# A change to a kernel

A Trainium2 kernel in raw Bass. Each change is traced through the code before it is run; then its result is given, and at the end why.

## The inputs

From the reference program:

~~~python
kernel_name = 'mk_gnn_resnorm_d4_gnn_r16_100e24'
~~~

The reference program's inputs, by name, type and shape:

~~~text
x: float32 [6250, 160]
src: int32 [100000]
dst: int32 [100000]
edge_attr_16: float32 [100000, 16]
edge_attr_3: float32 [100000, 3]
edge_attr_4: float32 [100000, 4]
edge_attr_64: float32 [100000, 64]
edge_attr_8: float32 [100000, 8]
node_vec1: float32 [6250, 1]
L0_gnn_ln1_w0: float32 [64]
L0_gnn_ln1_b0: float32 [64]
L0_gnn_ln1_w1: float32 [32]
L0_gnn_ln2_w0: float32 [64]
L0_gnn_ln2_b0: float32 [64]
L0_gnn_ln2_w1: float32 [32]
L0_gnn_msrc_ws: float32 [64, 64]
L0_gnn_msrc_wv: float32 [32, 32]
L0_gnn_mdst_ws: float32 [64, 64]
L0_gnn_mdst_bs: float32 [64]
L0_gnn_mdst_wv: float32 [32, 32]
L0_gnn_rw1: float32 [64, 64]
L0_gnn_rb1: float32 [64]
L0_gnn_rg1: float32 [64]
L0_gnn_rbe1: float32 [64]
L0_gnn_rw2: float32 [64, 64]
L0_gnn_rb2: float32 [64]
L0_gnn_rg2: float32 [64]
L0_gnn_rbe2: float32 [64]
L0_gnn_rw3: float32 [64, 224]
L0_gnn_roff: float32 [224]
L0_gnn_lin_ws: float32 [96, 128]
L0_gnn_lin_bs: float32 [128]
L0_gnn_lin_wv: float32 [128, 32]
L0_gnn_alpha_dot: float32 [8, 8]
L0_gnn_proj_ws: float32 [64, 64]
L0_gnn_proj_bs: float32 [64]
L0_gnn_proj_wv: float32 [32, 32]
L0_gnn_f1_ws: float32 [64, 192]
L0_gnn_f1_bs: float32 [192]
L0_gnn_f1_wv: float32 [32, 64]
L0_gnn_f2_ws: float32 [128, 64]
L0_gnn_f2_bs: float32 [64]
L0_gnn_f2_wv: float32 [64, 32]
L1_gnn_W_skip0: float32 [64, 96]
L1_gnn_W_skip1: float32 [32, 32]
L1_gnn_W_nl0: float32 [64, 64]
L1_gnn_W_nl1: float32 [32, 32]
L1_gnn_W_fc1: float32 [64, 64]
L1_gnn_W_fc2: float32 [64, 224]
L1_gnn_W_out_s: float32 [96, 96]
L1_gnn_W_out_v: float32 [128, 32]
L2_gnn_gamma_s: float32 [64]
L2_gnn_beta_s: float32 [64]
L2_gnn_gamma_v: float32 [32]
L2_gnn_Ws_src: float32 [64, 64]
L2_gnn_Wv_src: float32 [32, 32]
L2_gnn_Ws_dst: float32 [64, 64]
L2_gnn_Wv_dst: float32 [32, 32]
L2_gnn_W_rbf: float32 [16, 224]
L2_gnn_W_alpha: float32 [96, 64]
L2_gnn_alpha_dot: float32 [1, 4, 16]
L2_gnn_Ws_val: float32 [96, 64]
L2_gnn_Wv_val: float32 [128, 32]
L2_gnn_Wg: float32 [64, 32]
L2_gnn_w2_ss: float32 [64]
L2_gnn_w2_sv: float32 [64]
L2_gnn_w2_vs: float32 [32]
L2_gnn_w2_vv0: float32 [32]
L2_gnn_w2_vv1: float32 [32]
L2_gnn_Ws_vlin: float32 [96, 64]
L2_gnn_Wv_vlin: float32 [128, 32]
L2_gnn_Wps: float32 [64, 64]
L2_gnn_Wpv: float32 [32, 32]
L3_gnn_W_sc_s: float32 [64, 64]
L3_gnn_W_sc_v: float32 [32, 32]
L3_gnn_W1_s: float32 [64, 64]
L3_gnn_W1_v: float32 [32, 32]
L3_gnn_W2_s: float32 [96, 64]
L3_gnn_W2_v: float32 [96, 32]
L3_gnn_W3: float32 [96, 1]
L3_gnn_fcW1: float32 [8, 64]
L3_gnn_fcW2: float32 [64, 192]
~~~

## The kernel

This version passes the check below. Parts that the changes do not touch are left out, as marked.

~~~python
from contextlib import ExitStack
import numpy as np
import concourse.bass as bass
from concourse import mybir
F32 = mybir.dt.float32
I32 = mybir.dt.int32
ALU = mybir.AluOpType
ACT = mybir.ActivationFunctionType
AX = mybir.AxisListType
P = 128
N_NODES, N_EDGES = 6250, 100000
C0, C1 = 64, 32
# ... lines 13 to 22 left out
ROWS = NPAD + P
ACC_W = (168, 480, 164, 384)
# ... lines 25 to 37 left out
    def sem(self, name):
        if name not in self.sems:
            self.sems[name] = self.nc.alloc_semaphore(f"{self.tag}_{name}")
        return self.sems[name]
# ... lines 42 to 81 left out
def setup(nc, ctx, D):
    N = Names(nc, ctx, "w")
    W = {}
    loads = []
    def tile(name, shape, *parts, dt=F32):
        W[name] = N.sb(name, shape, dt)
        loads.extend((W[name], region, src) for region, src in parts)
# ... lines 89 to 98 left out
    W["zeros"] = N.sb("zeros", [P, 2400])
# ... lines 100 to 161 left out
    with ExitStack() as inner:
# ... lines 163 to 231 left out
        def _(sp):
# ... lines 233 to 238 left out
            n = sum(clear(sp, W["zeros"], a, ACC_W[0], L.sem("clear")) for a in D["acc"][0])
            sp.wait_ge(L.sem("clear"), 16 * n)
# ... lines 241 to 254 left out
def clear(sp, zeros, acc, width, done):
    per = ROWS // P * width
    flat = acc.rearrange("(p t) c -> p (t c)", p=P)
    n = 0
    for a in range(0, per, zeros.shape[1]):
        b = min(per, a + zeros.shape[1])
        sp.dma_start(flat[:, a:b], zeros[:, 0:b - a]).then_inc(done, 16)
        n += 1
    return n
# ... lines 264 to 296 left out
def pe_linear(nc, pe, i, F, FT, psF, psO, W, w, scalars, ident, S, tag, free_f, free_o, between=None):
# ... lines 298 to 399 left out
def pool_scatter(nc, pool, i, u, j, T, acc, S):
    passed = S.sem("pool_passed")
    wait_apart(pool, S.sem("rows"), i + 1, passed)
    for k in range(TM):
        wait_apart(pool, S.sem("sums"), i * TM + k + 1, passed)
        wait_apart(pool, S.sem(f"added{k}"), i * 16, passed)
        pool.indirect_dma_start(acc[k], bass.IndirectOffsetOnAxis(T["row"][u][:, k:k + 1], 0), T["sums"][u][:, k, :], None,
# ... lines 407 to 412 left out
        sem = S.sem
# ... lines 414 to 616 left out
def softmax_weights(nc, W, D, logits, probs, H, tag, clears):
    with ExitStack() as ctx:
# ... lines 619 to 630 left out
        sem = S.sem
        block = ctx.enter_context(nc.Block())
        @block.sync
        def _(sp):
# ... lines 635 to 637 left out
            n = sum(clear(sp, W["zeros"], a, ACC_W[layer], sem("clear")) for layer in clears for a in D["acc"][layer])
            if n:
                sp.wait_ge(sem("clear"), 16 * n)
# ... lines 641 to 725 left out
def attention_sums(nc, W, D, probs, layer, H, tag):
    HS, HV = C0 // H, C1 // H
    width = CX + H
    acc = D["acc"][layer]
    with ExitStack() as ctx:
# ... lines 731 to 737 left out
        sem = S.sem
# ... lines 739 to 783 left out
        def _(pool):
            def body(i_of):
                if m := i_of(2):
                    pool_scatter(nc, pool, *m, T, acc, S)
# ... lines 788 to 790 left out
def convolution_edges(nc, W, D, layer, gather_by, sum_by, tag):
# ... lines 792 to 795 left out
    acc = D["acc"][layer]
    with ExitStack() as ctx:
# ... lines 798 to 816 left out
        sem = S.sem
# ... lines 818 to 835 left out
        def _(pool):
            def body(i_of):
                if m := i_of(LAST):
                    pool_scatter(nc, pool, *m, T, acc, S)
# ... lines 840 to 934 left out
        sem = S.sem
# ... lines 936 to 1130 left out
class Group:
    def __init__(self, S, n, post, pre, n_tab, H):
# ... lines 1133 to 1142 left out
        if post is not None:
            self.ag = [sb(f"ag{k}", [P, G, ACC_W[post]]) for k in range(TM)]
        if post in (0, 2):
            self.den, self.ratio = sb("den", [P, G, H]), sb("ratio", [P, G, H])
        if post == 0:
            self.th, self.fv = sb("th", [P, G, 64]), sb("fv", [P, G, 192])
            self.sc, self.scT = sb("sc", [P, G, P]), sb("scT", [P, G * P])
            self.fvTa, self.fvTb = sb("fvTa", [P, G * P]), sb("fvTb", [64, G * P])
        if post == 1:
            self.th = sb("th", [P, G, C1])
        if post in (1, 3):
            self.gT = [sb(f"gT{d}", [P if post == 1 else 96, G * P]) for d in range(3)]
            self.aT = sb("aT", [96, G * P])
        if post == 3:
            self.ang, self.whole_t = sb("ang", [P, 2, G]), sb("whole_t", [P, 2, G])
            self.turns_i = sb("turns_i", [P, 2, G], I32)
            self.skip = sb("skip", [P, G, CX])
        if pre is not None:
            self.tab = sb("tab", [P, n_tab, G, CX])
        else:
            self.final = sb("final", [P, G, CX])
def node_phase(nc, W, D, post, pre):
    PI = float(np.pi)
    norms = W["norm"][(pre or 0)] if pre in (0, 1) else None
    stages = []
    def stats(tag):
        stages.extend(tag + n for n in ("mean", "scale_mean", "centre", "square", "sum", "var", "root", "norm"))
    if post is not None:
        stages += ["pair", "sum"]
        if post in (0, 2):
            stages += ["denom", "recip", "ratio", "share"] if post == 0 else ["denom", "recip", "share"]
        if post == 0:
            stages += ["bias", "merged"]
        if post in (1, 3):
            stages += ["turn_s", "move_s", "turn_v", "move_v", "turn_x", "move_x", "product", "product_v"]
        else:
            stages += ["turn_a", "move_a", "product"]
        if post == 0:
            stages += ["residual"]
            stats("ln2_")
            stages += ["turn_n", "move_n", "f1", "attr", "scalars", "gate_t", "gate_v", "gated", "turn_f", "move_f", "f2", "f2_bias",
                       "f2_attr", "both", "whole"]
        if post == 1:
            stages += ["silu", "gate_t", "gate_half", "gated", "whole"]
        if post == 2:
            stages += ["twice", "whole"]
        if post == 3:
            stages += ["angle", "attr", "turns", "turns_i", "turns_f", "reduce", "shift", "shift_gt", "shift_in", "sine", "skip_attr",
                       "conv_attr", "mix_a", "mix_b", "mix_c", "whole"]
        stats("end_")
    if pre is not None:
        if pre in (0, 2):
            stats("pre_")
        stages += ["turn_p", "move_p", "tables", "move_t"]
        if pre == 3:
            stages += ["tab_attr"]
    L = len(stages)
    index = {n: k for k, n in enumerate(stages)}
    SECOND = G * P
    n_tab = {0: 2, 2: 2, 1: 1, 3: 1}[pre] if pre is not None else 1
    used = None if post is None else "turn_a" if post in (0, 2) else "move_v"
    H = ACC_W[post] - CX if post in (0, 2) else 1
    HS, HV = C0 // H, C1 // H
    with ExitStack() as ctx:
        S = Names(nc, ctx, f"n{post}{pre}".replace("None", "x"))
        sem = S.sem
        both = [Group(S, n, post, pre, n_tab, H) for n in range(2)]
        X = lambda B, j: W["x"][:, bass.ds((j * 2 + B.n) * G, G), :]
        NA = lambda B, j: W["na"][:, bass.ds((j * 2 + B.n) * G, G)]
        rows = lambda t, g: t.rearrange("(p t) c -> p t c", p=P)[:, bass.ds(g * G, G), :]
        block = ctx.enter_context(nc.Block())
        def at(eng, name, B, j):
            eng.wait_ge(B.done, j * L + index[name])
        @block.sync
        def _(sp):
            def load(B, j):
                for k in range(TM):
                    sp.dma_start(B.ag[k][:, :, :], rows(D["acc"][post][k][0:NPAD, :], j * 2 + B.n)).then_inc(B.loaded, 16)
            def store(B, j):
                if pre is not None:
                    for n, name in enumerate(("tab_src", "tab_dst")[0:n_tab]):
                        sp.dma_start(rows(D[name], j * 2 + B.n), B.tab[:, n, :, :]).then_inc(B.stored, 16)
                else:
                    sp.dma_start(rows(D["out"], j * 2 + B.n), B.final[:, :, :]).then_inc(B.stored, 16)
# ... lines 1227 to 1234 stand in the diff
                        wait_apart(sp, B.done, (j - 1) * L + index[used], sem("sp_passed"))
                        load(B, j)
                for B in both:
                    wait_apart(sp, B.done, j * L, sem("sp_passed"))
                    store(B, j - 1)
            for B in both:
                sp.wait_ge(B.done, PAIRS * L)
# ... lines 1242 to 1249 stand in the diff
                for tag in ("ln2_", "end_", "pre_"):
                    if tag + "root" in index:
                        for B in both:
                            at(pool, tag + "root", B, j)
                            nc.gpsimd.tensor_tensor(B.st[:, :, :], B.st[:, :, :], W["half"][:, 0:2 * G].rearrange("p (a t) -> p a t", a=2), ALU.pow)\
                                .then_inc(B.done, 1)
                if norms is not None:
                    share = norms[:, bass.ds(j * (ET // PAIRS), ET // PAIRS)]
                    nc.gpsimd.tensor_tensor(share, share, W["half"][:, 0:ET // PAIRS], ALU.pow).then_inc(sem("norms"), 1)
        @block.tensor
        def _(pe):
            ident = W["ident"]
            def turn(src, a, b, to, base=0):
                for t in range(G):
                    last = nc.tensor.transpose(to[0:b - a, base + P * t:base + P * t + P], src[:, t, a:b], ident[:, :])
                return last
            def times(to, a, *pairs):
                for t in range(G):
                    for n, (f, w) in enumerate(pairs):
                        last = nc.tensor.matmul(to[:, t, a:a + w.shape[1]], f[:, P * t:P * t + P], w, start=(n == 0), stop=(n == len(pairs) - 1),
                                                skip_group_check=True)
                return last
            def at(eng, name, B, j):
                wait_apart(eng, B.done, j * L + index[name], sem("pe_passed"))
            pe.wait_ge(sem("ones"), 2)
            with pe.Fori(0, PAIRS) as j:
                if post in (0, 2):
                    for B in both:
                        at(pe, "turn_a", B, j)
                        turn(B.nrm, 0, C0, B.psA)
                        turn(B.nrm, C0, CX, B.psA, SECOND).then_inc(B.done, 1)
                    for B in both:
                        at(pe, "product", B, j)
                        if post == 0:
                            times(B.wideB, 0, (B.sT[:, :], W["l0_proj_s"][:, :]))
                        else:
                            times(B.wideB, 0, (B.sT[0:64, :], W["l2_proj_s"][:, :]))
                        times(B.wideB, C0, (B.vT[:, :], W[f"l{post}_proj_v"][:, :])).then_inc(B.done, 1)
                if post == 0:
                    for B in both:
                        at(pe, "turn_n", B, j)
                        turn(B.nrm, 0, C0, B.psA)
                        turn(B.nrm, C0, CX, B.psA, SECOND).then_inc(B.done, 1)
                    for B in both:
                        at(pe, "f1", B, j)
                        times(B.wideB, 0, (B.sT[:, :], W["l0_f1_s"][:, :]))
                        times(B.wideA, 0, (B.vT[:, :], W["l0_f1_v"][:, :])).then_inc(B.done, 1)
                    for B in both:
                        at(pe, "turn_f", B, j)
                        turn(B.sc, 0, P, B.psA)
                        turn(B.fv, 0, P, B.psA, SECOND)
                        turn(B.fv, P, 192, B.psB).then_inc(B.done, 1)
                    for B in both:
                        at(pe, "f2", B, j)
                        times(B.wideB, 0, (B.scT[:, :], W["l0_f2_s"][:, :]))
                        times(B.wideB, C0, (B.fvTa[:, :], W["l0_f2_va"][:, :]), (B.fvTb[:, :], W["l0_f2_vb"][:, :])).then_inc(B.done, 1)
                if post in (1, 3):
                    per = 128 if post == 1 else 96
                    for B in both:
                        at(pe, "turn_s", B, j)
                        turn(B.ag[0], 0, 96, B.psA)
                        turn(B.ag[0], 96, 96 + per, B.psA, SECOND).then_inc(B.done, 1)
                    for B in both:
                        at(pe, "turn_v", B, j)
                        turn(B.ag[0], 96 + per, 96 + 2 * per, B.psA)
                        turn(B.ag[0], 96 + 2 * per, 96 + 3 * per, B.psA, SECOND).then_inc(B.done, 1)
                    for B in both:
                        at(pe, "turn_x", B, j)
                        for t in range(G):
                            nc.tensor.transpose(B.psA[0:64, P * t:P * t + P], B.res[:, t, 0:C0], ident[:, :])
                            last = nc.tensor.transpose(B.psA[0:96, SECOND + P * t:SECOND + P * t + P], B.res[:, t, C0:CX], ident[:, :])
                        last.then_inc(B.done, 1)
                    if post == 1:
                        for B in both:
                            at(pe, "product", B, j)
                            times(B.wideB, 0, (B.aT[:, :], W["l1_out_s"][:, :]), (B.sT[0:64, :], W["l1_skip_s"][:, :])).then_inc(B.done, 1)
                        for B in both:
                            at(pe, "product_v", B, j)
                            for t in range(G):
                                c = slice(P * t, P * t + P)
                                nc.tensor.matmul(B.wideA[:, t, 0:C1V], B.vT[:, c], W["l1_skip_v"][:, :], start=True, stop=False, skip_group_check=True)
                                for d in range(3):
                                    last = nc.tensor.matmul(B.wideA[:, t, C1 * d:C1 * d + C1], B.gT[d][:, c], W["l1_out_v"][:, :], start=False,
                                                            stop=True, skip_group_check=True)
                            last.then_inc(B.done, 1)
                    else:
                        for B in both:
                            at(pe, "product", B, j)
                            times(B.wideB, 0, (B.aT[:, :], W["l3_w2_s"][:, :]))
                            for d in range(3):
                                last = times(B.wideB, 65 + C1 * d, (B.gT[d][:, :], W["l3_w2_v"][:, :]))
                            last.then_inc(B.done, 1)
                        for B in both:
                            at(pe, "product_v", B, j)
                            times(B.wideA, 0, (B.sT[0:64, :], W["l3_sc_s"][:, :]))
                            times(B.wideA, C0, (B.vT[:, :], W["l3_sc_v"][:, :])).then_inc(B.done, 1)
                if pre is not None:
                    for B in both:
                        src = B.nrm if pre in (0, 2) else B.out
                        at(pe, "turn_p", B, j)
                        turn(src, 0, C0, B.psA)
                        turn(src, C0, CX, B.psA, SECOND).then_inc(B.done, 1)
                    for B in both:
                        at(pe, "tables", B, j)
                        times(B.wideB, 0, (B.sT[0:W[f"l{pre}_tab_s"].shape[0], :], W[f"l{pre}_tab_s"][:, :]))
                        times(B.wideA, 0, (B.vT[:, :], W[f"l{pre}_tab_v"][:, :])).then_inc(B.done, 1)
        @block.scalar
        def _(act):
            def move(to, src, n, scale=1.0, bias=0.0):
                if isinstance(scale, float) and isinstance(bias, float):
                    return nc.scalar.activation(to[0:n, :], src[0:n, 0:G * P], ACT.Copy)
                return nc.scalar.activation(to[0:n, :], src[0:n, 0:G * P], ACT.Identity, scale=scale, bias=bias)
            def square(tag, source, j):
                for B in both:
                    src = source(B)
# ... lines 1365 to 1370 stand in the diff
                        at(act, "move_a", B, j)
                        move(B.sT, B.psA, 64)
                        move(B.vT, B.second, 96).then_inc(B.done, 1)
                if post == 0:
                    square("ln2_", lambda B: B.res, j)
                    for B in both:
                        at(act, "move_n", B, j)
                        move(B.sT, B.psA, 64, W["l0_ln2_w0"][:, 0:1], W["l0_ln2_b0"][:, 0:1])
                        move(B.vT, B.second, 96, W["l0_ln2_w1"][:, 0:1]).then_inc(B.done, 1)
                    for B in both:
                        at(act, "scalars", B, j)
                        for t in range(G):
                            last = nc.scalar.activation(B.sc[:, t, :], B.wideB[:, t, 0:P], ACT.Silu, scale=B.attr[:, 0, t:t + 1])
                        last.then_inc(B.done, 1)
                    for B in both:
                        at(act, "gate_t", B, j)
                        for t in range(G):
                            last = nc.scalar.activation(B.th[:, t, :], B.wideB[:, t, P:192], ACT.Tanh, scale=B.attr[:, 1, t:t + 1])
                        last.then_inc(B.done, 1)
                    for B in both:
                        at(act, "gate_v", B, j)
                        for t in range(G):
                            last = nc.scalar.activation(B.fv[:, t, :], B.wideA[:, t, 0:192], ACT.Copy, scale=B.attr[:, 1, t:t + 1])
                        last.then_inc(B.done, 1)
                    for B in both:
                        at(act, "move_f", B, j)
                        move(B.scT, B.psA, P)
                        move(B.fvTa, B.second, P)
                        move(B.fvTb, B.psB, 64).then_inc(B.done, 1)
                if post in (1, 3):
                    per = 128 if post == 1 else 96
                    for B in both:
                        at(act, "move_s", B, j)
                        move(B.aT, B.psA, 96)
                        move(B.gT[0], B.second, per).then_inc(B.done, 1)
                    for B in both:
                        at(act, "move_v", B, j)
                        move(B.gT[1], B.psA, per)
                        move(B.gT[2], B.second, per).then_inc(B.done, 1)
                    for B in both:
                        at(act, "move_x", B, j)
                        move(B.sT, B.psA, 64)
                        move(B.vT, B.second, 96).then_inc(B.done, 1)
                if post == 1:
                    for B in both:
                        at(act, "silu", B, j)
                        nc.scalar.activation(B.out[:, :, 0:C0], B.wideB[:, :, 0:C0], ACT.Silu).then_inc(B.done, 1)
                    for B in both:
                        at(act, "gate_t", B, j)
                        nc.scalar.activation(B.th[:, :, :], B.wideB[:, :, C0:96], ACT.Tanh, scale=0.5).then_inc(B.done, 1)
                if post == 3:
                    for B in both:
                        at(act, "sine", B, j)
                        nc.scalar.activation(B.whole_t[:, :, :], B.ang[:, :, :], ACT.Sin).then_inc(B.done, 1)
                if post is not None:
                    for B in both:
                        at(act, "end_square", B, j)
                        nc.scalar.activation(B.sqr[:, :, :], B.cen[:, :, :], ACT.Square).then_inc(B.done, 1)
                if pre in (0, 2):
                    square("pre_", lambda B: B.out, j)
                if pre is not None:
                    for B in both:
                        at(act, "move_p", B, j)
                        if pre == 0:
                            move(B.sT, B.psA, 64, W["l0_ln1_w0"][:, 0:1], W["l0_ln1_b0"][:, 0:1])
                            last = move(B.vT, B.second, 96, W["l0_ln1_w1"][:, 0:1])
                        elif pre == 2:
                            move(B.sT, B.psA, 64, W["l2_gamma_s"][:, 0:1], W["l2_beta_s"][:, 0:1])
                            last = move(B.vT, B.second, 96, W["l2_gamma_v"][:, 0:1])
                        else:
                            move(B.sT, B.psA, 64)
                            last = move(B.vT, B.second, 96)
                        last.then_inc(B.done, 1)
                    for B in both:
                        at(act, "move_t", B, j)
                        act.wait_ge(B.stored, j * 16 * n_tab)
                        for n in range(n_tab):
# ... lines 1448 to 1453 stand in the diff
            def by_head(t, a, c):
                return t[:, :, a:a + c * H].rearrange("p t (h c) -> p t h c", h=H)
            def reduce(to, src):
                return nc.vector.tensor_reduce(to, src, AX.X, ALU.add)
            def stats_eq(tag, source, j, dv, eps):
                scalars, vectors = lambda B: source(B)[:, :, 0:C0], lambda B: source(B)[:, :, C0:CX]
                for B in both:
                    at(dve, tag + "mean", B, j)
                    reduce(B.st[:, 0, :], scalars(B)).then_inc(B.done, 1)
                for B in both:
                    at(dve, tag + "scale_mean", B, j)
                    ts(B.st[:, 0, :], B.st[:, 0, :], -1.0 / C0, None, ALU.mult).then_inc(B.done, 1)
                for B in both:
                    at(dve, tag + "centre", B, j)
                    tt(B.cen[:, :, 0:C0], scalars(B), bcast(B.st[:, 0, :], 2, C0), ALU.add).then_inc(B.done, 1)
                for B in both:
                    at(dve, tag + "sum", B, j)
                    reduce(B.st[:, 0, :], B.sqr[:, :, 0:C0])
                    reduce(B.st[:, 1, :], B.sqr[:, :, C0:CX]).then_inc(B.done, 1)
                for B in both:
                    at(dve, tag + "var", B, j)
                    ts(B.st[:, 0, :], B.st[:, 0, :], 1.0 / C0, eps, ALU.mult, ALU.add)
                    ts(B.st[:, 1, :], B.st[:, 1, :], 1.0 / dv, eps, ALU.mult, ALU.add).then_inc(B.done, 1)
                for B in both:
                    at(dve, tag + "norm", B, j)
                    tt(B.nrm[:, :, 0:C0], B.cen[:, :, 0:C0], bcast(B.st[:, 0, :], 2, C0), ALU.mult)
                    tt(B.nrm[:, :, C0:CX], vectors(B), bcast(B.st[:, 1, :], 2, C1V), ALU.mult).then_inc(B.done, 1)
            for B in both:
                nc.vector.memset(B.sT[64:65, :], 1.0).then_inc(sem("ones"), 1)
            with dve.Fori(0, PAIRS) as j:
                if post is not None:
                    for B in both:
                        at(dve, "pair", B, j)
                        dve.wait_ge(B.loaded, (j + 1) * 16 * TM)
                        tt(B.ag[0][:, :, :], B.ag[0][:, :, :], B.ag[1][:, :, :], ALU.add)
                        tt(B.ag[2][:, :, :], B.ag[2][:, :, :], B.ag[3][:, :, :], ALU.add)
                        nc.vector.tensor_copy(B.res[:, :, :], X(B, j)).then_inc(B.done, 1)
                    for B in both:
                        at(dve, "sum", B, j)
                        tt(B.ag[0][:, :, :], B.ag[0][:, :, :], B.ag[2][:, :, :], ALU.add).then_inc(B.done, 1)
                if post in (0, 2):
                    total = lambda B: B.ag[0][:, :, CX:CX + H]
                    for B in both:
                        at(dve, "denom", B, j)
                        ts(B.den[:, :, :], total(B), 1e-12 if post == 0 else 1e-16, None, ALU.add).then_inc(B.done, 1)
                    for B in both:
                        at(dve, "recip", B, j)
                        nc.vector.reciprocal(B.den[:, :, :], B.den[:, :, :]).then_inc(B.done, 1)
                    if post == 0:
                        for B in both:
                            at(dve, "ratio", B, j)
                            tt(B.ratio[:, :, :], total(B), B.den[:, :, :], ALU.mult).then_inc(B.done, 1)
                    for B in both:
                        at(dve, "share", B, j)
                        tt(by_head(B.nrm, 0, HS), by_head(B.ag[0], 0, HS), bcast(B.den[:, :, :], 3, HS), ALU.mult)
                        for d in range(3):
                            last = tt(by_head(B.nrm, C0 + C1 * d, HV), by_head(B.ag[0], C0 + C1 * d, HV), bcast(B.den[:, :, :], 3, HV), ALU.mult)
                        last.then_inc(B.done, 1)
                if post == 0:
                    for B in both:
                        at(dve, "bias", B, j)
                        tt(by_head(B.cen, 0, HS), bcast(W["l0_bias"][:, 64:128], 1, G).rearrange("p t (h c) -> p t h c", h=H),
                           bcast(B.ratio[:, :, :], 3, HS), ALU.mult).then_inc(B.done, 1)
                    for B in both:
                        at(dve, "merged", B, j)
                        tt(B.nrm[:, :, 0:C0], B.nrm[:, :, 0:C0], B.cen[:, :, 0:C0], ALU.add).then_inc(B.done, 1)
                if post == 0:
                    for B in both:
                        at(dve, "residual", B, j)
                        tt(B.res[:, :, :], X(B, j), B.wideB[:, :, 0:CX], ALU.add).then_inc(B.done, 1)
                    stats_eq("ln2_", lambda B: B.res, j, C1V, 1e-5)
                    for B in both:
                        at(dve, "attr", B, j)
                        nc.vector.tensor_copy(B.attr[:, 0, :], NA(B, j))
                        ts(B.attr[:, 1, :], NA(B, j), 0.5, None, ALU.mult).then_inc(B.done, 1)
                    for B in both:
                        at(dve, "gated", B, j)
                        for d in range(3):
                            v = B.fv[:, :, 64 * d:64 * d + 64]
                            last = stt(out=v, in0=B.th[:, :, :], scalar=1.0, in1=v, op0=ALU.add, op1=ALU.mult)
# ... lines 1534 to 1629 left out
                if post is not None:
# ... lines 1631 to 1646 left out
                    for B in both:
                        at(dve, "end_norm", B, j)
                        if pre is None:
# ... lines 1650 to 1654 left out
                if pre in (0, 2):
                    if post is None:
# ... lines 1657 to 1667 left out
        W = setup(nc, ctx, D)
# ... lines 1669 to 1695 left out
def kernel(**inputs):
# ... lines 1697 to 1713 left out
    D = {}
    for k, a in arrays.items():
        D[k] = nc.dram_tensor("in_" + k, a.shape, mybir.dt.from_np(a.dtype), kind="ExternalInput").ap()
    for k in ("tab_src", "tab_dst"):
        D[k] = nc.dram_tensor(k, (NPAD, CX), F32, kind="Internal").ap()
    D["val"] = nc.dram_tensor("val", (P, ET, CX), F32, kind="Internal").ap()
    D["acc"] = [[nc.dram_tensor(f"acc{n}{k}", (ROWS, w), F32, kind="Internal").ap() for k in range(TM)] for n, w in enumerate(ACC_W)]
# ... lines 1721 to 1726 left out
~~~

## The check

Each version is built for the chip and then run in the instruction-level simulator with its race detector on. The run must end, and the outputs must be finite and agree with the reference within bounds. A version can fail by a data race, a semaphore race, a deadlock, NaN or inf, wrong values, a read of memory that it has not written, or a refusal by the build. The simulator fills memory that was never written with NaN and refuses most reads of bytes that still belong to an earlier tile.

## Change 1, to the kernel above

~~~diff
--- before.py
+++ after.py
@@ -1227,8 +1227,6 @@
             if post is not None:
                 for B in both:
                     load(B, 0)
-            else:
-                n = sum(clear(sp, W["zeros"], a, ACC_W[1], sem("clear")) for a in D["acc"][1])
             with sp.Fori(1, PAIRS) as j:
                 if post is not None:
                     for B in both:
@@ -1242,8 +1240,6 @@
                 store(B, PAIRS - 1)
             for B in both:
                 sp.wait_ge(B.stored, 16 * PAIRS * n_tab)
-            if post is None:
-                sp.wait_ge(sem("clear"), 16 * n)
         @block.gpsimd
         def _(pool):
             with pool.Fori(0, PAIRS) as j:
@@ -1365,6 +1361,8 @@
                     at(act, tag + "square", B, j)
                     nc.scalar.activation(B.sqr[:, :, 0:C0], B.cen[:, :, 0:C0], ACT.Square)
                     nc.scalar.activation(B.sqr[:, :, C0:CX], src[:, :, C0:CX], ACT.Square).then_inc(B.done, 1)
+            if post is None:
+                n_clear = sum(clear(act, W["zeros"], a, ACC_W[1], sem("clear")) for a in D["acc"][1])
             with act.Fori(0, PAIRS) as j:
                 if post in (0, 2):
                     for B in both:
@@ -1448,6 +1446,8 @@
                             nc.scalar.activation(B.tab[:, n, :, 0:C0], B.wideB[:, :, C0 * n:C0 * n + C0], ACT.Copy)
                             last = nc.scalar.activation(B.tab[:, n, :, C0:CX], B.wideA[:, :, C1V * n:C1V * n + C1V], ACT.Copy)
                         last.then_inc(B.done, 1)
+            if post is None:
+                act.wait_ge(sem("clear"), 16 * n_clear)
         @block.vector
         def _(dve):
             tt, ts, stt = nc.vector.tensor_tensor, nc.vector.tensor_scalar, nc.vector.scalar_tensor_tensor
~~~

### Trace

1. The diff, hunk by hunk.
 - Sync, before its Fori: drops the `else` that issued `clear(sp, W["zeros"], a, ACC_W[1], sem("clear"))`, touching `W["zeros"]` (SBUF), the DRAM tensors `D["acc"][1]` and semaphore `clear`.
 - Sync, tail: drops `sp.wait_ge(sem("clear"), 16 * n)`.
 - Scalar, before its Fori: adds the same `clear` with `act`, result in `n_clear`.
 - Scalar, after its Fori: adds `act.wait_ge(sem("clear"), 16 * n_clear)`.

2. Guards. The old pair ran for `post is None`; the new pair tests `post is None` too. Both new lines sit at block-function level, outside `act.Fori`, so each is emitted once. `norms` and `n_tab` show that this is a phase with `pre` set, so `move_t` exists. The sync side keeps `load(B, 0)` under `post is not None`. Does sync still use `n` afterwards? The `n` in `store` comes from its own `enumerate`, and no remaining printed sync line reads the dropped one.

3. Count. `clear` increments by 16 and adds one to `n` per DMA. Width is 480, `per = ROWS // P * 480`, and each slice is at most 2400 columns, or five 480-wide rows per partition. NPAD is left out; for an illustrative 50 rows per partition plus the extra one, `per` is 24480: slices 0:2400, 2400:4800, middle 12000:14400, last 24000:24480. That gives 11 DMAs per tensor, 44 over the four `acc` copies implied by four `ag` loads, and a final value of 704. The wait asks for exactly the total whatever NPAD is. The name `n_clear` matters: `for n in range(n_tab)` in `move_t` rebinds `n` in the same Python function, but leaves `n_clear` alone.

4. Can another increment meet the wait? Semaphore names are prefixed by the `Names` object, here `S = Names(nc, ctx, f"n{post}{pre}"...)`. Within this phase, the printed code increments `clear` only through this call. All DMAs share the semaphore, so an intermediate value names no particular DMA; the only wait is for the full sum, at which each DMA must have given all 16. The Trainium skill's DMA page says that only the full increment means the data landed. That closes the count as a completion test.

5. Operand legality. The source is SBUF `zeros[:, 0:b - a]`, the destination DRAM, both fp32, with no cast, accumulation or transpose. The same DMA page names ACT as a hardware descriptor issuer alongside SP, so plain copies are allowed there. Partitions come from dim 0, 128 of them; each run is contiguous along the row, far from 65,535 descriptors per engine.

6. Who writes the zeros before ACT starts reading? The memset is in left-out setup lines. The printed setup already has sync read `zeros` to clear `acc[0]` and waits for that clear, so the bytes exist before setup ends. Does ACT learn of this across the block boundary? In this phase PE reads `W["ident"]` and Pool reads `W["half"]` without a phase-local wait on their setup producers, so block boundaries carry the order for engines besides sync. Another printed write to `zeros` is absent; two readers would not conflict.

7. Neighbours on ACT. Before the clear stands only the definition of `square`; after it, trip 0 begins with `pre_square`, waiting on `B.done`. The DMAs touch neither `B.sqr`, `psA`, `tab` nor any PSUM bank. Could ACT block in issuing while others wait for its stage? The added DMAs have no wait, and their data movement needs no stage of `done`; ACT then proceeds. On a middle trip ACT waits for `B.stored >= j * 16 * n_tab`; for pre 0, that is 32j. Sync still stores trip j-1 after `done >= j*L`, so this dependency is unchanged. At the last trip sync stores `PAIRS - 1` and waits `16 * PAIRS * n_tab`, with no dependence on the clear.

8. Who waits before `acc[1]` is scattered into? Removing sync's wait would expose unfinished zero writes if ACT merely issued them. ACT's added tail wait requires all increments before ACT ends its block, and the later `pool_scatter` lies in another block. The boundary used in step 6 joins ACT as well. This phase itself performs no load from `acc`, since `post` is None.

9. Forecast. No fault was met. The riskiest access is the DRAM zeroing of `acc[1]` moved to ACT's queue, closed by `act.wait_ge(sem("clear"), 16 * n_clear)` ahead of the block end. The unprinted boundary mechanism remains a small uncertainty. The version should pass.

Verdict before the run: it passes the check (chance of passing: 94 in 100).

### Result

The version passed the check.

## Why change 1 passed

A near version failed with a semaphore race:

~~~text
SemaphoreRace: Activation (I-692) waits for semaphore $116 nx0_clear >= 16, which can be met by Activation (I-516) (incremented it to 16) and also by Activation (I-563) (incremented it to 768): on hardware the wait may pass after either.
~~~

From that version to this one:

~~~diff
--- before.py
+++ after.py
@@ -1363,5 +1363,5 @@
                     nc.scalar.activation(B.sqr[:, :, C0:CX], src[:, :, C0:CX], ACT.Square).then_inc(B.done, 1)
             if post is None:
-                n = sum(clear(act, W["zeros"], a, ACC_W[1], sem("clear")) for a in D["acc"][1])
+                n_clear = sum(clear(act, W["zeros"], a, ACC_W[1], sem("clear")) for a in D["acc"][1])
             with act.Fori(0, PAIRS) as j:
                 if post in (0, 2):
@@ -1448,5 +1448,5 @@
                         last.then_inc(B.done, 1)
             if post is None:
-                act.wait_ge(sem("clear"), 16 * n)
+                act.wait_ge(sem("clear"), 16 * n_clear)
         @block.vector
         def _(dve):
~~~

The easiest place to break was the tail wait. In the scalar block the count is taken before the loop, and the `move_t` loop `for n in range(n_tab)` lies between the count and the wait in the same Python function. The near version stored the count in `n`. For pre 0, `n_tab` is 2, so that loop leaves `n` at 1, and `act.wait_ge(sem("clear"), 16 * n)` becomes a wait for 16.

The message names that wait: I-692 on `nx0_clear >= 16`, which I-516 meets by bringing it to 16 and I-563 also meets by bringing it to 768. 768 is 48 DMAs of 16, or 12 per `acc` tensor over four tensors. A wait for 16 therefore says nothing about all the clears.

`n_clear` is not rebound, so the wait asks for the full sum that this phase's clears post. That the rebinding shrinks the wait comes from the code. That only a full increment means data has landed, and that an intermediate value with several DMAs in flight does not name one, comes from the Trainium skill's DMA page. The old sync block was safe because `store` has its own scope for `n`. The block boundary that carries the result to the later scatter is not printed.

The trace in hindsight. The forecast was right. Step 3 decided it: it saw that the `move_t` loop rebinds `n` and "leaves `n_clear` alone", which is exactly what the near version's message confirms.

Step 7 is false in "Before the clear stands only the definition of `square`": `move` is defined there too; both are definitions, so nothing is issued earlier. Step 2 is false in that "`norms` and `n_tab` show" that `pre` is set: both expressions also provide for `pre` None. The conclusion is true, since the `nx0` in the message is the tag for post None and pre 0. The 11 DMAs and 704 in step 3 follow from an assumed 50 rows, as stated; the near run shows 48 DMAs and 768.

Steps 6 and 8 rested on left-out lines: the write of `zeros` and what the block boundary orders. The pass settles both for the simulator; a chip run was not run.

To carry over. When a wait's count is moved into another engine's function, check whether a Python loop variable between the count and the wait rebinds that name, since a shrunken count lets the wait pass before all the DMAs have landed.
